# A change to a kernel

A Trainium2 kernel in raw Bass. Each change is traced through the code before it is run; then its result is given, and at the end why.

## The inputs

From the reference program:

~~~python
kernel_name = 'mk_cond_resid_d4_seqx_r4_c98ce7'
~~~

The reference program's inputs, by name, type and shape:

~~~text
x: float32 [32, 64, 1024]
itok_B_0_15: int32 [32]
itok_B_0_2: int32 [32]
itok_B_0_7: int32 [32]
L0_cond_weights: float32 [16, 64, 64]
L1_cond_W: float32 [1024, 1024]
L1_cond_lora_A: float32 [16, 1024, 16]
L1_cond_lora_B: float32 [16, 16, 1024]
L2_cond_W: float32 [1024, 1024]
L2_cond_lora_A: float32 [5, 1024, 32]
L2_cond_lora_B_w: float32 [1024, 32]
L3_cond_W: float32 [1024, 1024]
L3_cond_Wr: float32 [8, 1024]
L3_cond_A: float32 [8, 16, 1024]
L3_cond_B: float32 [8, 1024, 16]
~~~

## The kernel

This version passes the check below. Parts that the changes do not touch are left out, as marked.

~~~python
from contextlib import ExitStack
import concourse.bass as bass
from concourse import mybir
F32 = mybir.dt.float32
F32R = mybir.dt.float32r
I32 = mybir.dt.int32
U32 = mybir.dt.uint32
ALU = mybir.AluOpType
ACT = mybir.ActivationFunctionType
P = 128
BANK = 512
LANG_BIAS = 5.0
SCALE2 = 16 / 32
SCALE3 = 32.0 / 16.0
def cond_resid_kernel(nc, x, idx_adapter, idx_labeler, idx_language, w0, w1, a1, w2, a2, b2, w3, b3, out):
    B, T, D = out.shape
    _, NA, _, R1 = a1.shape
    _, NL, _, R2 = a2.shape
    E = w3.shape[2] - D - b3.shape[0]
    R3 = b3.shape[0] // E
    K = D // P
    PER = P // T
    NB = B // PER
    assert PER == 2 and K == 8 and D == 2 * BANK and E * R3 == P and NB % 2 == 0
    ER = E * R3
    C3 = ER + E
# ... lines 27 to 32 left out
    LORA = NA * R1 // P
    ROWS = LORA + K
# ... lines 35 to 39 left out
    ACC_A = 3 * (K + 1)
    ACC_B = 3 * ROWS
    def f32(ap):
        return ap.bitcast(F32)
    def above(engine, semaphore, value):
        if not isinstance(value, int) or value > 0:
            engine.wait_ge(semaphore, value)
# ... lines 47 to 57 left out
    def at(name, shape, dtype, offset):
        return nc.alloc_sbuf_tensor_at(name, shape, dtype, offset=offset)
# ... lines 60 to 64 left out
    EY = [Y0, Y0 + 8 * K * WIDTH[0], Y0 + 8 * K * (WIDTH[0] + WIDTH[1])]
    W2S = pair("w2s", [P, K, D], X0)
    KH = K // 2
    HALF = 4 * KH * BANK
    MR = [at("mr_left", [P, K, BANK], F32, X0 + 2 * HALF), at("mr_right", [P, K, BANK], F32, X0)]
    TR = [at(f"tr{n + 1}", [P, KH, BANK], F32, X0 + (4 + n) * HALF) for n in range(4)]
    LOW = dict(b11=X0 + 2 * HALF, b21=X0 + 3 * HALF, b22=X0 + HALF, **{f"t{n + 1}": X0 + (4 + n) * HALF for n in range(4)})
    HIGH = dict(b11=EY[2], t1=EY[2] + HALF, t2=EY[0], b21=EY[0] + HALF, t3=EY[0] + 2 * HALF,
                b22=EY[1], t4=EY[1] + HALF)
# ... lines 74 to 83 left out
    TBA = at("tba", [P, K, A2C], F32, Z0)
    TBC = at("tbc", [P, K, C3], F32, Z0 + 4 * K * A2C)
    W1T = [pair("w1t0", [P, K, P], Z0 + 27136), pair("w1t1", [P, K, P], Z0 + 18944)]
    raw = [at(f"raw{n}", [P, K, P], F32, R0 + 4096 * n) for n in range(2)]
# ... lines 88 to 92 left out
    def small(name, shape, dtype=F32):
        size = 4
        for n in shape[1:]:
            size *= n
        t = at(name, shape, dtype, q[0])
        q[0] += -(-size // 32) * 32
        return t
    ident = small("ident", [P, P])
    idx_a = small("idx_a", [1, B], I32)
    idx_l = small("idx_l", [1, B], I32)
    lang = small("lang", [P, B], I32)
    langf = small("langf", [P, NB])
    iota = small("iota", [P, E])
    bias = small("bias", [P, NB, E])
    lg = small("lg", [P, E])
    top = small("top", [P, 8])
    topi = small("topi", [P, 8], U32)
    topf = small("topf", [P, 2])
    ex = small("ex", [P, 1])
    den = small("den", [P, 1])
    gw = small("gw", [P, 2])
    gm = small("gm", [P, 2, E])
    gate = small("gate", [P, E])
    late = q[0]
    b2stage = small("b2stage", [SEG2, BANK], F32R)
    assert q[0] <= 229344
    q[0] = late
    XN = (small("xn_hi", [P, SC], F32R), small("xn_lo", [P, SC], F32R))
    GHT = [(small(f"ght{s}_hi", [P, P], F32R), small(f"ght{s}_lo", [P, P], F32R)) for s in range(2)]
    h1c = small("h1c", [P, 2 * SEG1], F32R)
    gh = at("gh", [P, E, R3], F32, q[0])
    h2c = small("h2c", [P, 4, R2], F32R)
    assert q[0] <= 229344
    S = pair("s", [P, K, SC], EY[2] + 2 * HALF)
    CS = pair("cs", [P, KH, P], EY[0] + 3 * HALF)
    B3 = pair("b3", [P, D], EY[1] + 2 * HALF)
    b3raw = at("b3raw", [P, D], F32, EY[1] + 2 * HALF + 4 * D)
    assert EY[1] + 2 * HALF + 8 * D <= EY[2] and EY[2] + 2 * HALF + 8 * K * SC <= Z0
    B1C = D + C3 + PER * R2
    after_a2 = Z0 + 4 * K * A2C
    DS = pair("ds", [P, KH, P], after_a2 + 4 * B1C)
# ... lines 134 to 137 left out
    tmp = small("tmp", [P, KH, P])
    h1T = [small(f"h1T{s}", [2 * SEG1, P], F32R) for s in range(2)]
    assert q[0] <= Z0 + 27136
    h2T = [at(f"h2T{s}", [SEG2, P], F32R, R0 + 11264 + 512 * s) for s in range(2)]
    XA = W1T[0]
    XB = pair("xb", [P, K, P], X0)
    ost = [at(f"ost{n}", [P, BANK], F32, a) for n, a in enumerate((after_a2 + 4 * B1C, after_a2 + 4 * B1C + 2048,
# ... lines 145 to 150 stand in the diff
    with ExitStack() as ctx:
        bank = [ctx.enter_context(nc.psum_tensor(f"bank{n}", [P, BANK], F32)) for n in range(8)]
        def sem(name):
            return ctx.enter_context(nc.semaphore(name))
        b1scr = nc.dram_tensor("b1scr", (NA, 3, R1, XC), F32).ap()
        b2scr = nc.dram_tensor("b2scr", (SEG2, D + C3), F32).ap()
# ... lines 157 to 163 left out
        s_raw = [sem(f"s_raw{n}") for n in range(2)]
        s_id = sem("s_id")
        s_cst = sem("s_cst")
# ... lines 167 to 179 left out
        s_acc = sem("s_acc")
        s_acch = sem("s_acch")
        s_accl = sem("s_accl")
        s_b2st = sem("s_b2st")
# ... lines 184 to 188 left out
        s_b2s = sem("s_b2s")
        s_b3 = sem("s_b3")
        s_b3h = sem("s_b3h")
        s_b3l = sem("s_b3l")
        s_bd = sem("s_bd")
        s_bdc = sem("s_bdc")
        s_s0h = sem("s_s0h")
        s_s0l = sem("s_s0l")
# ... lines 197 to 202 stand in the diff
        s_oph = sem("s_oph")
        s_opl = sem("s_opl")
        s_sel = sem("s_sel")
        s_a1c = sem("s_a1c")
        s_z = sem("s_z")
# ... lines 208 to 210 left out
        s_wide = sem("s_wide")
        s_cp = sem("s_cp")
        s_add = sem("s_add")
        s_xmh = sem("s_xmh")
        s_xml = sem("s_xml")
        s_small = sem("s_small")
# ... lines 217 to 223 left out
        s_dc = sem("s_dc")
        s_top = sem("s_top")
        s_ex = sem("s_ex")
        s_gh = sem("s_gh")
        s_mix = sem("s_mix")
        s_y = sem("s_y")
        s_ya = sem("s_ya")
        s_yd = sem("s_yd")
        s_st = [sem(f"s_st{n}") for n in range(4)]
        NP = NB // 2
        LAST = ROWS - 1 - LORA
# ... lines 235 to 248 stand in the diff
            if c == 0:
                places.append((F3C, WIDTH[0], b1scr_rows[:, :, :, D + A2COL[0]:XC]))
            return places
        TILES = ((0, 0), (0, 1), (1, 1), (1, 0))
        BA, BB, BC, BD_, YB, RT = 0, 1, 2, 3, 4, 6
        Z1, Z2 = slice(SC, SC + P), slice(SC + P, SC + 2 * P)
# ... lines 255 to 271 left out
        def _(sp):
# ... lines 273 to 300 left out
            def store_lora(r):
                dst = b1scr[r * P // R1:(r + 1) * P // R1]
# ... lines 303 to 382 left out
        def _(pool):
# ... lines 384 to 388 left out
            def add_identities(items):
                for kind, n in items:
# ... lines 391 to 400 left out
                    nc.gpsimd.tensor_tensor(blk, blk, ident[:, :], ALU.add).then_inc(s_diag, 1)
            def store_b2(m):
                c = ORDER[m]
                pool.wait_ge(s_accl, (K + 1) * (m + 1))
                pool.dma_start(b2scr[:, COLUMN[c]:COLUMN[c] + WIDTH_A[c]], f32(b2stage[:, 0:WIDTH_A[c]])).then_inc(s_b2st, 16)
# ... lines 406 to 413 left out
            def diagonal(b, s, free):
                pool.wait_ge(s_w0[s], 16 * b + 32 - 16 * s)
                nc.gpsimd.tensor_tensor(bdraw[s][:, :], bdraw[s][:, :], ident[:, :], ALU.add).then_inc(s_bdc, 1)
                there, spare = held(pool, 2 * b + 1), held(pool, free)
                pool.wait_ge(s_id, 2)
                above(pool, s_mix, spare)
                pool.wait_ge(s_bdc, there)
# ... lines 421 to 431 stand in the diff
                for at_, n, src in chosen:
                    nc.gpsimd.tensor_copy(S[0][:, :, at_:at_ + n], src).then_inc(s_a1c, 1)
                pool.wait_ge(s_id, 2)
                pool.wait_ge(s_a1c, there)
                for at_, n, src in chosen:
                    nc.gpsimd.tensor_tensor(S[1][:, :, at_:at_ + n], src, f32(S[0][:, :, at_:at_ + n]), ALU.subtract).then_inc(s_sel, 1)
            def combine(out_, a, b, op):
                return nc.gpsimd.tensor_tensor(out_, a, b, op).then_inc(s_tr, 1)
            def right_of(n, k):
                b12, b21, b22 = MR[1][:, k, :], MR[0][:, KH + k, :], MR[1][:, KH + k, :]
                if n == 2:
                    pool.wait_ge(s_tr, formed(1, k))
                    combine(TR[1][:, k, :], b22, TR[0][:, k, :], ALU.subtract)
                elif n == 3:
                    combine(TR[2][:, k, :], b22, b12, ALU.subtract)
                else:
                    pool.wait_ge(s_tr, formed(2, k))
                    combine(TR[3][:, k, :], b21, TR[1][:, k, :], ALU.subtract)
            def row_there(k):
                pool.wait_ge(s_ra, 4 * k + 4)
# ... lines 452 to 458 stand in the diff
                row_there(k)
                if k < KH:
                    combine(TR[0][:, k, :], MR[1][:, k, :], MR[0][:, k, :], ALU.subtract)
                else:
                    for n in (3, 2, 4):
                        right_of(n, k - KH)
# ... lines 465 to 503 stand in the diff
        @block.scalar
        def _(act):
            def g_hi(n):
# ... lines 507 to 513 left out
                nc.scalar.activation(G[c][0][:, k, :], graw[c][:, k, :], ACT.Copy).then_inc(s_g3h, 1)
            def w1_hi(r, u):
                if not (isinstance(r, int) and r == 0):
                    act.wait_ge(s_acc, ACC_A + 3 * (r - 1))
                if isinstance(r, int) and r < LORA:
                    act.wait_ge(s_raw[u], 16)
                else:
                    act.wait_ge(s_diag1, r - LORA + 1)
                nc.scalar.activation(W1T[u][0][:, :, :], raw[u][:, :, :], ACT.Copy).then_inc(s_w1h, 1)
# ... lines 523 to 536 left out
            for m, c in enumerate(ORDER):
                w = WIDTH_A[c]
                for ob in range(K + 1):
                    for g in BETWEEN.get((m, ob), ()):
                        g_hi(g)
                    if m == 2 and ob in (1, 2):
                        part = A2PART[ob - 1]
# ... lines 544 to 563 left out
            def rows_raw(r, u, chunks=(1, 2)):
                row = bass.ds(r - LORA, 1)
# ... lines 566 to 583 left out
            def split_hi(name, ks):
                nc.scalar.activation(MO[name][0][:, ks, :], RAWOF[name][:, ks, :], ACT.Copy).then_inc(s_mh, 1)
            def operand_hi(dst, src):
                nc.scalar.activation(dst, src, ACT.Copy).then_inc(s_oph, 1)
            def left_hi(p):
                act.wait_ge(s_raw[0], 16 * p + 16 * (ROWS // 2 + 1))
                above(act, s_add, 3 * p)
                operand_hi(XA[0][:, :, :], raw[0][:, :, :])
            def xn_hi(b, to):
                act.wait_ge(s_nar, b + 1)
                above(act, s_small, 3 * b - 2)
                nc.scalar.activation(XN[0][:, :], bank[to][:, 0:SC], ACT.Copy).then_inc(s_xnh, 1)
            def h1_t(b, s):
                act.wait_ge(s_th, 2 * b + 1)
                nc.scalar.activation(h1T[s][:, :], bank[RT + s][0:2 * SEG1, Z1], ACT.Copy).then_inc(s_hts, 1)
            def h2_t(b, s):
                act.wait_ge(s_th, 2 * b + 2)
                nc.scalar.activation(h2T[s][:, :], bank[RT + s][0:SEG2, Z2], ACT.Copy).then_inc(s_hts, 1)
            def ght_hi(b, s):
                act.wait_ge(s_tg, b + 1)
                nc.scalar.activation(GHT[s][0][:, :], bank[RT + s][:, Z1], ACT.Copy).then_inc(s_ghh, 1)
            def exp_of(b):
                act.wait_ge(s_top, b + 1)
# ... lines 607 to 659 stand in the diff
                h2_t(b1, 1)
                if not last:
                    left_hi(p + 1)
                act.wait_ge(s_wide, made + PRODUCT["p3"])
                xm_hi(1, bank[BD_])
                exp_of(b1)
# ... lines 666 to 701 stand in the diff
        @block.vector
        def _(dve):
            V = nc.vector
            def lo(dst, src, hi, signal):
                V.tensor_tensor(dst, src, f32(hi), ALU.subtract).then_inc(signal, 1)
# ... lines 707 to 713 left out
            V.memset(ex[:, :], 0.0).then_inc(s_tab, 1)
# ... lines 715 to 721 left out
            V.memset(f32(B2X[1][:, :, R2:2 * R2]), 0.0).then_inc(s_b2l, 1)
            n = 0
            for m, c in enumerate(ORDER):
                w = WIDTH_A[c]
                for ob in range(K + 1):
                    for g in BETWEEN.get((m, ob), ()):
                        g_lo(g)
                    if m == 2 and ob in (1, 2):
                        part = A2PART[ob - 1]
# ... lines 731 to 753 left out
            def rows_raw(r, u):
                row = bass.ds(r - LORA, 1)
                w = D - 2 * F3C
                dve.wait_ge(s_id, 2)
                dve.wait_ge(s_acc, 3 * r + (ACC_A + 1))
                for dst, lo_, n in ((TBC[:, row, :], w, C3), (TBA[:, row, 0:3 * R2], w + C3, 3 * R2), (MR[1][:, row, 2 * F3C - BANK:BANK], 0, w)):
                    V.tensor_copy(dst.rearrange("p a n -> p (a n)"), stage_bank(u, 0)[:, lo_:lo_ + n]).then_inc(s_rd, 1)
# ... lines 761 to 787 left out
            def split_lo(name, ks, hi_count):
                dve.wait_ge(s_mh, hi_count)
                lo(MO[name][1][:, ks, :], RAWOF[name][:, ks, :], MO[name][0][:, ks, :], s_ml)
            def operand_lo(dst, src, hi, count):
                dve.wait_ge(s_oph, count)
                lo(dst, src, hi, s_opl)
            def left_lo(p):
                operand_lo(XA[1][:, :, :], raw[0][:, :, :], XA[0][:, :, :], OPS * p + 1)
            def xn_lo(b, to):
                dve.wait_ge(s_xnh, b + 1)
                lo(XN[1][:, :], bank[to][:, 0:SC], XN[0][:, :], s_xnl)
            def xm_lo(slot, src, count):
                dve.wait_ge(s_xmh, count)
                lo(XM[slot][1], src[:, :], XM[slot][0], s_xml)
            def ght_lo(b, s):
                dve.wait_ge(s_ghh, b + 1)
                lo(GHT[s][1][:, :], bank[RT + s][:, Z1], GHT[s][0][:, :], s_ghl)
            STEPS = 13
            NARROW_STEPS = 2
            class Steps:
                def __init__(self, b, at_):
                    self.b, self.n = b, at_
                def then(self, ins):
                    ins.then_inc(s_dc, 1)
                    self.n += 1
                def hold(self):
                    dve.wait_ge(s_dc, self.n)
            def first_low_rank(b, s, steps):
# ... lines 816 to 825 left out
            def second_low_rank(b, s, steps):
# ... lines 827 to 837 left out
            def route(b, s, steps):
# ... lines 839 to 844 left out
                V.max(top[:, :], lg[:, :]).then_inc(s_top, 1)
# ... lines 846 to 850 left out
            def gates(b, s, steps):
# ... lines 852 to 858 left out
                steps.hold()
                for m in range(2):
                    steps.then(V.tensor_scalar(gm[:, m, :], iota[:, :], topf[:, m:m + 1], gw[:, m:m + 1], ALU.is_equal, ALU.mult))
                steps.hold()
                steps.then(V.tensor_tensor(gate[:, :], gm[:, 0, :], gm[:, 1, :], ALU.add))
# ... lines 864 to 913 stand in the diff
                xm_lo(1, bank[BD_], 4 * p + 2)
                gates(b1, 1, steps)
# ... lines 916 to 948 stand in the diff
            def product(to, ob, c, ks):
                w = WIDTH_A[c]
                for k in ks:
# ... lines 952 to 981 left out
            def rows(r, u):
                for j, c in enumerate(ORDER):
                    if j == 0:
                        pe.wait_ge(s_w1l, r + 1)
                    if isinstance(r, int) and r == 0:
                        pe.wait_ge(s_accl, ACC_A - 2 + j)
                    elif isinstance(r, int) and LORA <= r < 2 + LORA:
                        pe.wait_ge(s_accl, ACC_A + 3 * (r - 2) + j + 1)
                    elif not isinstance(r, int):
                        if j == 0:
                            pe.wait_ge(s_rd, 3 * r + (3 - 3 * (2 + LORA)))
                        else:
                            pe.wait_ge(s_ra, 4 * r + (2 * j - 4 * (2 + LORA)))
# ... lines 995 to 998 left out
                    ins.then_inc(s_acc, 1)
            pe.wait_ge(s_a2l, 2)
            for r in range(2 + LORA):
                rows(r, r % 2)
            with pe.Fori(1 + LORA // 2, ROWS // 2) as i:
                rows(2 * i, 0)
# ... lines 1005 to 1010 stand in the diff
                        ins = nc.tensor.matmul(bank[to][:, 0:SC], left[a][:, k, :], S[z][:, k, :], start=(k == 0 and (a, z) == TERMS[0]),
                                               stop=(k == K - 1 and (a, z) == TERMS[-1]), skip_group_check=True)
                ins.then_inc(s_nar, 1)
            LEFT = dict(p1=(XA, 0), p5=(CS, 0), p6=(DS, 0), p2=(XA, KH), p7=(CS, 0), p3=(XB, 0), p4=(XB, KH))
            RIGHT = dict(p1="b11", p5="t1", p6="t2", p2="b21", p7="t3", p3="b22", p4="t4")
            TO = dict(p1=BA, p5=BC, p6=BB, p2=BA, p7=BB, p3=BD_, p4=BB)
            OPENS = ("p1", "p5", "p6")
            def part(name, lo_, hi_):
# ... lines 1019 to 1023 left out
                if hi_ == 3 * KH:
                    ins.then_inc(s_wide, 1)
            def mixed(b, s):
                pe.wait_ge(s_bd, b + 1)
                pe.wait_ge(s_xnl, b + 1)
                for a, z in TERMS:
                    ins = nc.tensor.matmul(bank[RT + s][:, 0:SC], BD[s][a][:, :], XN[z][:, :], start=(a, z) == TERMS[0],
                                           stop=(a, z) == TERMS[-1], skip_group_check=True)
                ins.then_inc(s_small, 1)
            def h1_across(b, s):
                pe.wait_ge(s_h1c, 2 * b + 2)
                nc.tensor.matmul(bank[RT + s][0:2 * SEG1, Z1], f32(h1c[:, :]), ident[:, :], is_transpose=True, start=False, stop=True,
                                 skip_group_check=True).then_inc(s_th, 1)
            def h1_into(b, s, p):
                pe.wait_ge(s_hts, 2 * b + 1)
                pe.wait_ge(s_b1s[s], 64 * p + 64)
                nc.tensor.matmul(bank[RT + s][:, 0:C3 + PER * R2], h1T[s][:, :], b1s[s][:, D:], start=False, stop=True,
                                 skip_group_check=True).then_inc(s_small, 1)
            def h2_across(b, s):
                pe.wait_ge(s_h2c, 2 * b + 2)
                nc.tensor.matmul(bank[RT + s][0:SEG2, Z2], f32(h2c[:, :, :]).rearrange("p m r -> p (m r)"), ident[:, :], is_transpose=True,
                                 start=False, stop=True, skip_group_check=True).then_inc(s_th, 1)
            def h2_into(b, s):
                pe.wait_ge(s_hts, 2 * b + 2)
                nc.tensor.matmul(bank[RT + s][:, 0:C3], h2T[s][:, :], b2s[:, D:D + C3], start=False, stop=True,
                                 skip_group_check=True).then_inc(s_small, 1)
            def gated_across(b, s):
                pe.wait_ge(s_gh, b + 1)
                nc.tensor.transpose(bank[RT + s][:, Z1], gh[:, :, :].rearrange("p e r -> p (e r)"), ident[:, :]).then_inc(s_tg, 1)
            def tile(p, n, first, last):
# ... lines 1054 to 1061 left out
                ins.then_inc(s_mix, 1)
                nc.tensor.matmul(to[:, :], h1T[s][:, :], b1s[s][:, cols], start=False, stop=False, skip_group_check=True)
                nc.tensor.matmul(to[:, :], h2T[s][:, :], b2s[:, cols], start=False, stop=False, skip_group_check=True)
                pe.wait_ge(s_ghl, 2 * p + s + 1)
                if first and n == 0:
                    pe.wait_ge(s_b3l, 1)
# ... lines 1068 to 1139 stand in the diff
_OUTS = [((32, 64, 1024), "float32")]
def lay_out(x, itok_B_0_15, itok_B_0_2, itok_B_0_7, L0_cond_weights, L1_cond_W, L1_cond_lora_A, L1_cond_lora_B,
            L2_cond_W, L2_cond_lora_A, L2_cond_lora_B_w, L3_cond_W, L3_cond_Wr, L3_cond_A, L3_cond_B):
    import numpy as _np
# ... lines 1144 to 1147 left out
    D = x.shape[2]
# ... lines 1149 to 1178 left out
~~~

## The check

Each version is built for the chip and then run in the instruction-level simulator with its race detector on. The run must end, and the outputs must be finite and agree with the reference within bounds. A version can fail by a data race, a semaphore race, a deadlock, NaN or inf, wrong values, a read of memory that it has not written, or a refusal by the build. The simulator fills memory that was never written with NaN and refuses most reads of bytes that still belong to an earlier tile.

## Change 1, to the kernel above

~~~diff
--- before.py
+++ after.py
@@ -145,6 +145,7 @@
                                                                  X0 + 2048, X0 + 6144))]
     def wide(t):
         return t.rearrange("p k n -> p (k n)")
+    sum0 = at("sum0", [P, KH, P], F32, after_a2 + 4 * B1C + 2048)
     held_p1 = at("held_p1", [P, BANK], F32, Z0 + 27136)
     held_p5 = at("held_p5", [P, BANK], F32, Z0 + 27136 + 4096)
     XM = [[wide(CS[z][:, :, :]) for z in range(2)], [wide(XB[z][:, 0:KH, :]) for z in range(2)]]
@@ -197,6 +198,7 @@
         s_ra = sem("s_ra")
         s_rd = sem("s_rd")
         s_tr = sem("s_tr")
+        s_trd = sem("s_trd")
         s_mh = sem("s_mh")
         s_ml = sem("s_ml")
         s_sum = sem("s_sum")
@@ -235,14 +237,14 @@
         OPS = 6
         PRODUCTS = 7
         PRODUCT = {n: i + 1 for i, n in enumerate(("p1", "p5", "p6", "p2", "p7", "p3", "p4"))}
-        SPLIT_HI = {n: i + 1 for i, n in enumerate(("b11", "t1", "t2a", "b21a", "t3a", "t2b", "b21b", "t3b", "b22", "t4"))}
-        SPLIT_LO = {n: i + 1 for i, n in enumerate(("b11", "t1a", "t2a", "b21a", "t1b", "t2b", "b21b", "t3a", "t3b", "b22", "t4"))}
+        SPLIT_HI = {n: i + 1 for i, n in enumerate(("b11", "t1", "t2a", "b21a", "t2b", "b21b", "t3a", "t3b", "b22", "t4"))}
+        SPLIT_LO = {n: i + 1 for i, n in enumerate(("b11", "t1a", "t2a", "t1b", "t2b", "b21a", "b21b", "t3a", "t3b", "b22", "t4"))}
+        BACK_SUM = {n: i + 1 for i, n in enumerate(("t2", "t4", "t3"))}
         FRONT, BACK, WHOLE = slice(0, KH - 1), slice(KH - 1, KH), slice(0, KH)
         def formed(combination, k):
             if combination == 1:
                 return k + 1
-            n = KH + 3 * k
-            return n + (dict(t3=1, t2=2, t4=3) if k < KH - 1 else dict(t2=1, t4=2, t3=3))[f"t{combination}"]
+            return KH + 3 * k + dict(t3=1, t2=2, t4=3)[f"t{combination}"]
         def in_place(b1scr_rows, c):
             runs = [(0, WIDTH[2])] if c == 2 else [(0, F3C)]
             places = [(lo, hi, b1scr_rows[:, :, :, COLUMN[c] + lo:COLUMN[c] + hi]) for lo, hi in runs]
@@ -421,11 +423,12 @@
                 nc.gpsimd.tensor_copy(BD[s][0][:, :], bdraw[s][:, :]).then_inc(s_bdc, 1)
                 pool.wait_ge(s_bdc, 2 * b + 2)
                 nc.gpsimd.tensor_tensor(BD[s][1][:, :], bdraw[s][:, :], f32(BD[s][0][:, :]), ALU.subtract).then_inc(s_bd, 1)
-            def select(b):
+            def choose(b):
                 a = [pool.value_load(idx_a[0:1, bass.ds(PER * b + h, 1)], min_val=0, max_val=NA - 1) for h in range(PER)]
                 l = [pool.value_load(idx_l[0:1, bass.ds(PER * b + h, 1)], min_val=0, max_val=NL - 1) for h in range(PER)]
-                chosen = [(C3 + h * R2, R2, TBA[:, :, bass.ds(l[h] * R2, R2)]) for h in range(PER)] \
+                return [(C3 + h * R2, R2, TBA[:, :, bass.ds(l[h] * R2, R2)]) for h in range(PER)] \
                     + [(C3 + PER * R2 + h * R1, R1, a1raw[:, bass.ds(a[h], 1), :, :].rearrange("p a k r -> p (a k) r")) for h in range(PER)]
+            def take(b, chosen):
                 free, there = held(pool, b), held(pool, 4 * b + 4)
                 pool.wait_ge(s_id, 2)
                 above(pool, s_nar, free)
@@ -452,7 +455,7 @@
                 pool.wait_ge(s_rd, 3 * k + 3)
             def first_sum(p):
                 pool.wait_ge(s_raw[1], 16 * p + 16 * (ROWS // 2 + 1))
-                above(pool, s_opl, OPS * p)
+                pool.wait_ge(s_opl, OPS * p)
                 nc.gpsimd.tensor_tensor(tmp[:, :, :], raw[1][:, 0:KH, :], raw[1][:, KH:K, :], ALU.add).then_inc(s_sum, 1)
             pool.wait_ge(s_b1st, 16 * 12 * LORA)
             for k in range(K - 1):
@@ -465,39 +468,45 @@
             pool.wait_ge(s_idx, 48)
             pool.wait_ge(s_bdz, 2)
             pool.wait_ge(s_a1, 16)
+            r11, r12, r21, r22 = [raw[n // 2][:, n % 2 * KH:(n % 2 + 1) * KH, :] for n in range(4)]
+            pool.wait_ge(s_raw[1], 16 * (ROWS // 2 + 1))
+            nc.gpsimd.tensor_tensor(sum0[:, :, :], r21, r22, ALU.add).then_inc(s_sum, 1)
             diagonal(0, 0, 0)
             diagonal(1, 1, 0)
+            chosen = choose(0)
             pool.wait_ge(s_acc, ACC_A + ACC_B - 2)
             pool.wait_ge(s_rd, 3 * LAST + 2)
             pool.wait_ge(s_ra, 4 * LAST + 2)
-            select(0)
-            row_there(LAST)
-            right_of(2, KH - 1)
+            take(0, chosen)
+            pool.wait_ge(s_raw[0], 16 * (ROWS // 2 + 1))
+            pool.wait_ge(s_opl, 2)
+            nc.gpsimd.tensor_tensor(sum0[:, :, :], sum0[:, :, :], r11, ALU.subtract).then_inc(s_sum, 1)
             pool.wait_ge(s_acc, ACC_A + ACC_B)
-            first_sum(0)
-            right_of(4, KH - 1)
+            pool.wait_ge(s_sum, 2)
+            nc.gpsimd.tensor_tensor(tmp[:, :, :], r12, sum0[:, :, :], ALU.subtract).then_inc(s_sum, 1)
             nc.gpsimd.memset(f32(b1s[0][:, D + C3:]), 0.0).then_inc(s_b1z, 1)
             pool.wait_ge(s_s0l, 1)
             nc.gpsimd.memset(f32(b1s[1][:, D + C3:]), 0.0).then_inc(s_b1z, 1)
-            right_of(3, KH - 1)
+            take(1, choose(1))
+            pool.wait_ge(s_opl, 4)
+            nc.gpsimd.tensor_tensor(r21, r11, r21, ALU.subtract).then_inc(s_sum, 1)
+            def next_blocks(p):
+                take(2 * p + 2, choose(2 * p + 2))
+                first_sum(p + 1)
+                take(2 * p + 3, choose(2 * p + 3))
+                diagonal(2 * p + 2, 0, 4 * p + 2)
+                diagonal(2 * p + 3, 1, 4 * p + 4)
+            next_blocks(0)
             def pair_sums(p, last):
-                r11, r12, r21 = raw[0][:, 0:KH, :], raw[0][:, KH:K, :], raw[1][:, 0:KH, :]
                 pool.wait_ge(s_raw[0], 16 * p + 16 * (ROWS // 2 + 1))
                 pool.wait_ge(s_opl, OPS * p + 2)
                 nc.gpsimd.tensor_tensor(tmp[:, :, :], tmp[:, :, :], r11, ALU.subtract).then_inc(s_sum, 1)
-                if isinstance(p, int) and p == 0:
-                    select(1)
                 pool.wait_ge(s_opl, OPS * p + 3)
                 nc.gpsimd.tensor_tensor(tmp[:, :, :], r12, tmp[:, :, :], ALU.subtract).then_inc(s_sum, 1)
                 pool.wait_ge(s_opl, OPS * p + 4)
                 nc.gpsimd.tensor_tensor(r21, r11, r21, ALU.subtract).then_inc(s_sum, 1)
                 if not last:
-                    select(2 * p + 2)
-                    first_sum(p + 1)
-                    select(2 * p + 3)
-                    diagonal(2 * p + 2, 0, 4 * p + 2)
-                    diagonal(2 * p + 3, 1, 4 * p + 4)
-            pair_sums(0, False)
+                    next_blocks(p)
             with pool.Fori(1, NP - 1) as p:
                 pair_sums(p, False)
             pair_sums(NP - 1, True)
@@ -607,53 +616,103 @@
                 nc.scalar.activation(ex[:, :], top[:, 0:1], ACT.Exp, bias=top[:, 1:2], scale=-1.0).then_inc(s_ex, 1)
             def xm_hi(slot, src):
                 nc.scalar.activation(XM[slot][0], src[:, :], ACT.Copy).then_inc(s_xmh, 1)
+            def held_back(p, name, dst, src):
+                act.wait_ge(s_wide, PRODUCTS * p + PRODUCT[name])
+                nc.scalar.activation(dst[:, :], src[:, :], ACT.Copy).then_inc(s_cp, 1)
+            def last_tiles_hi(p):
+                act.wait_ge(s_add, 3 * p + 3)
+                act.wait_ge(s_mix, 4 * p + 1)
+                xm_hi(0, bank[BC])
+                act.wait_ge(s_y, 4 * p + 1)
+                nc.scalar.activation(ost[0][:, :], bank[YB][:, :], ACT.Copy).then_inc(s_ya, 1)
+                act.wait_ge(s_wide, PRODUCTS * p + PRODUCT["p4"])
+                act.wait_ge(s_mix, 4 * p + 2)
+                xm_hi(1, bank[BB])
+                act.wait_ge(s_y, 4 * p + 3)
+                nc.scalar.activation(ost[2][:, :], bank[YB][:, :], ACT.Copy).then_inc(s_ya, 1)
+            def first_pair_hi():
+                act.wait_ge(s_acc, ACC_A + ACC_B - 2)
+                act.wait_ge(s_ra, 4 * KH)
+                act.wait_ge(s_rd, 3 * KH)
+                split_hi("b11", WHOLE)
+                act.wait_ge(s_tr, formed(1, KH - 1))
+                split_hi("t1", WHOLE)
+                rows_raw(ROWS - 1, 1, [1])
+                act.wait_ge(s_sum, 1)
+                operand_hi(CS[0][:, :, :], sum0[:, :, :])
+                act.wait_ge(s_rd, 3 * LAST + 1)
+                nc.scalar.activation(S[0][:, :, 0:C3], TBC[:, :, :], ACT.Copy).then_inc(s_s0h, 1)
+                act.wait_ge(s_tr, formed(2, KH - 2))
+                split_hi("t2", FRONT)
+                rows_raw(ROWS - 1, 1, [2])
+                act.wait_ge(s_ra, 4 * LAST)
+                split_hi("b21", FRONT)
+                act.wait_ge(s_trd, BACK_SUM["t2"])
+                split_hi("t2", BACK)
+                act.wait_ge(s_ra, 4 * LAST + 4)
+                split_hi("b21", BACK)
+                split_hi("t3", FRONT)
+                act.wait_ge(s_trd, BACK_SUM["t3"])
+                split_hi("t3", BACK)
+                act.wait_ge(s_sum, 2)
+                operand_hi(DS[0][:, :, :], sum0[:, :, :])
+                act.wait_ge(s_raw[1], 16 * (ROWS // 2 + 1))
+                operand_hi(XB[0][:, :, :], raw[1][:, :, :])
+                act.wait_ge(s_b2st, 16 * 3)
+                xn_hi(0, YB)
+                held_back(0, "p1", held_p1, bank[BA])
+                held_back(0, "p5", held_p5, bank[BC])
+                h1_t(0, 0)
+                act.wait_ge(s_rd, 3 * LAST + 3)
+                split_hi("b22", WHOLE)
+                h2_t(0, 0)
+                act.wait_ge(s_sum, 4)
+                operand_hi(CS[0][:, :, :], r21)
+                xn_hi(1, YB)
+                operand_hi(XB[0][:, 0:KH, :], tmp[:, :, :])
+                act.wait_ge(s_trd, BACK_SUM["t4"])
+                split_hi("t4", WHOLE)
+                h1_t(1, 1)
+                exp_of(0)
+                act.wait_ge(s_wide, PRODUCT["p7"])
+                xm_hi(0, bank[BA])
+                act.wait_ge(s_b3, 16)
+                nc.scalar.activation(B3[0][:, :], b3raw[:, :], ACT.Copy).then_inc(s_b3h, 1)
+                h2_t(1, 1)
+                left_hi(1)
+                act.wait_ge(s_wide, PRODUCT["p3"])
+                xm_hi(1, bank[BD_])
+                ght_hi(0, 0)
+                exp_of(1)
+                xn_hi(2, YB + 1)
+                ght_hi(1, 1)
+                last_tiles_hi(0)
             def pair_hi(p, last):
                 b0, b1 = 2 * p, 2 * p + 1
-                first = isinstance(p, int) and p == 0
                 made = PRODUCTS * p
                 act.wait_ge(s_sum, 4 * p + 1)
-                if not first:
-                    act.wait_ge(s_mix, 4 * p - 1)
+                act.wait_ge(s_mix, 4 * p - 1)
                 operand_hi(CS[0][:, :, :], tmp[:, :, :])
-                if first:
-                    act.wait_ge(s_tr, formed(2, KH - 1))
-                    split_hi("t2", BACK)
-                    split_hi("b21", BACK)
+                h1_t(b0, 0)
                 act.wait_ge(s_sum, 4 * p + 2)
-                if not first:
-                    act.wait_ge(s_st[0], 16 * p)
-                    act.wait_ge(s_st[1], 16 * p)
+                act.wait_ge(s_st[0], 16 * p)
+                act.wait_ge(s_st[1], 16 * p)
                 operand_hi(DS[0][:, :, :], tmp[:, :, :])
-                h1_t(b0, 0)
-                act.wait_ge(s_wide, made + PRODUCT["p1"])
-                nc.scalar.activation(held_p1[:, :], bank[BA][:, :], ACT.Copy).then_inc(s_cp, 1)
+                held_back(p, "p1", held_p1, bank[BA])
                 act.wait_ge(s_raw[1], 16 * p + 16 * (ROWS // 2 + 1))
-                if first:
-                    act.wait_ge(s_tr, formed(3, KH - 1))
-                else:
-                    act.wait_ge(s_mix, 4 * p)
-                    act.wait_ge(s_st[2], 16 * p)
-                    act.wait_ge(s_st[3], 16 * p)
+                act.wait_ge(s_mix, 4 * p)
+                act.wait_ge(s_st[2], 16 * p)
+                act.wait_ge(s_st[3], 16 * p)
                 operand_hi(XB[0][:, :, :], raw[1][:, :, :])
-                if first:
-                    split_hi("t3", BACK)
                 h2_t(b0, 0)
-                act.wait_ge(s_wide, made + PRODUCT["p5"])
-                nc.scalar.activation(held_p5[:, :], bank[BC][:, :], ACT.Copy).then_inc(s_cp, 1)
+                held_back(p, "p5", held_p5, bank[BC])
                 act.wait_ge(s_sum, 4 * p + 4)
-                operand_hi(CS[0][:, :, :], raw[1][:, 0:KH, :])
-                if first:
-                    split_hi("b22", WHOLE)
+                operand_hi(CS[0][:, :, :], r21)
                 exp_of(b0)
                 xn_hi(b1, YB)
                 act.wait_ge(s_sum, 4 * p + 3)
                 operand_hi(XB[0][:, 0:KH, :], tmp[:, :, :])
-                if first:
-                    split_hi("t4", WHOLE)
                 ght_hi(b0, 0)
-                if first:
-                    act.wait_ge(s_b3, 16)
-                    nc.scalar.activation(B3[0][:, :], b3raw[:, :], ACT.Copy).then_inc(s_b3h, 1)
                 h1_t(b1, 1)
                 act.wait_ge(s_wide, made + PRODUCT["p7"])
                 xm_hi(0, bank[BA])
@@ -666,36 +725,11 @@
                 if not last:
                     xn_hi(b0 + 2, YB + 1)
                 ght_hi(b1, 1)
-                act.wait_ge(s_add, 3 * p + 3)
-                act.wait_ge(s_mix, 4 * p + 1)
-                xm_hi(0, bank[BC])
-                act.wait_ge(s_y, 4 * p + 1)
-                nc.scalar.activation(ost[0][:, :], bank[YB][:, :], ACT.Copy).then_inc(s_ya, 1)
-                act.wait_ge(s_wide, made + PRODUCT["p4"])
-                act.wait_ge(s_mix, 4 * p + 2)
-                xm_hi(1, bank[BB])
-                act.wait_ge(s_y, 4 * p + 3)
-                nc.scalar.activation(ost[2][:, :], bank[YB][:, :], ACT.Copy).then_inc(s_ya, 1)
-            act.wait_ge(s_acc, ACC_A + ACC_B - 2)
-            act.wait_ge(s_ra, 4 * KH)
-            act.wait_ge(s_rd, 3 * KH)
-            split_hi("b11", WHOLE)
-            act.wait_ge(s_tr, formed(1, KH - 1))
-            split_hi("t1", WHOLE)
-            act.wait_ge(s_rd, 3 * LAST + 1)
-            nc.scalar.activation(S[0][:, :, 0:C3], TBC[:, :, :], ACT.Copy).then_inc(s_s0h, 1)
-            rows_raw(ROWS - 1, 1, [1])
+                last_tiles_hi(p)
+            r21 = raw[1][:, 0:KH, :]
+            act.wait_ge(s_acc, ACC_A + ACC_B - 3)
             left_hi(0)
-            act.wait_ge(s_tr, formed(2, KH - 2))
-            split_hi("t2", FRONT)
-            act.wait_ge(s_ra, 4 * LAST)
-            act.wait_ge(s_rd, 3 * LAST)
-            split_hi("b21", FRONT)
-            split_hi("t3", FRONT)
-            rows_raw(ROWS - 1, 1, [2])
-            act.wait_ge(s_b2st, 16 * 3)
-            xn_hi(0, YB)
-            pair_hi(0, False)
+            first_pair_hi()
             with act.Fori(1, NP - 1) as p:
                 pair_hi(p, False)
             pair_hi(NP - 1, True)
@@ -864,50 +898,105 @@
                 steps.hold()
                 V.tensor_tensor(gh[:, :, :], nar[:, 0:ER].rearrange("p (e r) -> p e r", e=E),
                                 gate[:, :].unsqueeze(2).to_broadcast([P, E, R3]), ALU.mult).then_inc(s_gh, 1)
-            def pair_lo(p, last):
-                b0, b1 = 2 * p, 2 * p + 1
-                first = isinstance(p, int) and p == 0
-                made, ops = PRODUCTS * p, OPS * p
-                steps = Steps(p, 2 * STEPS * p)
-                operand_lo(CS[1][:, :, :], tmp[:, :, :], CS[0][:, :, :], ops + 2)
-                if first:
-                    dve.wait_ge(s_tr, formed(4, KH - 1))
-                    split_lo("t2", BACK, SPLIT_HI["t2b"])
-                first_low_rank(b0, 0, steps)
-                operand_lo(DS[1][:, :, :], tmp[:, :, :], DS[0][:, :, :], ops + 3)
-                if first:
-                    split_lo("b21", BACK, SPLIT_HI["b21b"])
-                second_low_rank(b0, 0, steps)
-                operand_lo(XB[1][:, :, :], raw[1][:, :, :], XB[0][:, :, :], ops + 4)
-                if first:
-                    dve.wait_ge(s_tr, formed(3, KH - 1))
-                    split_lo("t3", FRONT, SPLIT_HI["t3a"])
-                route(b0, 0, steps)
-                operand_lo(CS[1][:, :, :], raw[1][:, 0:KH, :], CS[0][:, :, :], ops + 5)
-                dve.wait_ge(s_wide, made + PRODUCT["p6"])
+            def sum_p1(p):
+                dve.wait_ge(s_wide, PRODUCTS * p + PRODUCT["p6"])
                 dve.wait_ge(s_cp, 2 * p + 1)
                 V.tensor_tensor(bank[BB][:, :], bank[BB][:, :], held_p1[:, :], ALU.add).then_inc(s_add, 1)
-                if first:
-                    split_lo("t3", BACK, SPLIT_HI["t3b"])
+            def sum_p5(p):
                 dve.wait_ge(s_add, 3 * p + 1)
                 dve.wait_ge(s_cp, 2 * p + 2)
                 V.tensor_tensor(bank[BD_][:, :], bank[BB][:, :], held_p5[:, :], ALU.add).then_inc(s_add, 1)
+            def sum_p7(p):
+                dve.wait_ge(s_wide, PRODUCTS * p + PRODUCT["p7"])
+                V.tensor_tensor(bank[BC][:, :], bank[BB][:, :], held_p5[:, :], ALU.add).then_inc(s_add, 1)
+            def last_tiles_lo(p):
+                xm_lo(0, bank[BC], 4 * p + 3)
+                xm_lo(1, bank[BB], 4 * p + 4)
+                for n in (1, 3):
+                    dve.wait_ge(s_y, 4 * p + n + 1)
+                    V.tensor_copy(ost[n][:, :], bank[YB + 1][:, :]).then_inc(s_yd, 1)
+            def back_sum(n, a, b):
+                row = slice(KH - 1, KH)
+                V.tensor_tensor(TR[n - 1][:, row, :], a, b, ALU.subtract).then_inc(s_trd, 1)
+            def first_pair_lo(steps):
+                left_lo(0)
+                rows_raw(ROWS - 1, 1)
+                dve.wait_ge(s_tr, formed(1, KH - 1))
+                split_lo("b11", WHOLE, SPLIT_HI["b11"])
+                dve.wait_ge(s_tr, formed(2, KH - 2))
+                split_lo("t1", FRONT, SPLIT_HI["t1"])
+                operand_lo(CS[1][:, :, :], sum0[:, :, :], CS[0][:, :, :], 2)
+                dve.wait_ge(s_s0h, 1)
+                lo(S[1][:, :, 0:C3], TBC[:, :, :], S[0][:, :, 0:C3], s_s0l)
+                dve.wait_ge(s_tr, formed(4, KH - 2))
+                split_lo("t2", FRONT, SPLIT_HI["t2a"])
+                b12, b22, b21 = MR[1][:, KH - 1:KH, :], MR[1][:, K - 1:K, :], MR[0][:, K - 1:K, :]
+                dve.wait_ge(s_ra, 4 * LAST + 4)
+                dve.wait_ge(s_rd, 3 * LAST + 3)
+                back_sum(2, b22, TR[0][:, BACK, :])
+                dve.wait_ge(s_trd, BACK_SUM["t2"])
+                split_lo("t1", BACK, SPLIT_HI["t1"])
+                back_sum(4, b21, TR[1][:, BACK, :])
+                back_sum(3, b22, b12)
+                dve.wait_ge(s_trd, BACK_SUM["t4"])
+                split_lo("t2", BACK, SPLIT_HI["t2b"])
+                split_lo("b21", FRONT, SPLIT_HI["b21a"])
+                dve.wait_ge(s_sum, 3)
+                operand_lo(DS[1][:, :, :], sum0[:, :, :], DS[0][:, :, :], 3)
+                split_lo("b21", BACK, SPLIT_HI["b21b"])
+                operand_lo(XB[1][:, :, :], raw[1][:, :, :], XB[0][:, :, :], 4)
+                dve.wait_ge(s_b2st, 16 * 3)
+                V.memset(f32(h1c[:, :]), 0.0).then_inc(s_z, 1)
+                xn_lo(0, YB)
+                dve.wait_ge(s_z, 1)
+                dve.wait_ge(s_cst, E + 4)
+                first_low_rank(0, 0, steps)
+                split_lo("t3", FRONT, SPLIT_HI["t3a"])
+                second_low_rank(0, 0, steps)
+                sum_p1(0)
+                split_lo("t3", BACK, SPLIT_HI["t3b"])
+                sum_p5(0)
+                operand_lo(CS[1][:, :, :], r21, CS[0][:, :, :], 5)
+                split_lo("b22", WHOLE, SPLIT_HI["b22"])
+                xn_lo(1, YB)
+                operand_lo(XB[1][:, 0:KH, :], tmp[:, :, :], XB[0][:, 0:KH, :], 6)
+                first_low_rank(1, 1, steps)
+                split_lo("t4", WHOLE, SPLIT_HI["t4"])
+                route(0, 0, steps)
+                sum_p7(0)
+                gates(0, 0, steps)
+                second_low_rank(1, 1, steps)
+                xm_lo(0, bank[BA], 1)
+                dve.wait_ge(s_b3h, 1)
+                lo(B3[1][:, :], b3raw[:, :], B3[0][:, :], s_b3l)
+                left_lo(1)
+                xm_lo(1, bank[BD_], 2)
+                ght_lo(0, 0)
+                route(1, 1, steps)
+                gates(1, 1, steps)
+                xn_lo(2, YB + 1)
+                ght_lo(1, 1)
+                last_tiles_lo(0)
+            def pair_lo(p, last, steps):
+                b0, b1 = 2 * p, 2 * p + 1
+                ops = OPS * p
+                operand_lo(CS[1][:, :, :], tmp[:, :, :], CS[0][:, :, :], ops + 2)
+                first_low_rank(b0, 0, steps)
+                operand_lo(DS[1][:, :, :], tmp[:, :, :], DS[0][:, :, :], ops + 3)
+                second_low_rank(b0, 0, steps)
+                operand_lo(XB[1][:, :, :], raw[1][:, :, :], XB[0][:, :, :], ops + 4)
+                route(b0, 0, steps)
+                operand_lo(CS[1][:, :, :], r21, CS[0][:, :, :], ops + 5)
                 gates(b0, 0, steps)
-                if first:
-                    split_lo("b22", WHOLE, SPLIT_HI["b22"])
+                sum_p1(p)
+                sum_p5(p)
                 xn_lo(b1, YB)
                 operand_lo(XB[1][:, 0:KH, :], tmp[:, :, :], XB[0][:, 0:KH, :], ops + 6)
                 first_low_rank(b1, 1, steps)
                 ght_lo(b0, 0)
-                if first:
-                    split_lo("t4", WHOLE, SPLIT_HI["t4"])
                 second_low_rank(b1, 1, steps)
-                dve.wait_ge(s_wide, made + PRODUCT["p7"])
-                V.tensor_tensor(bank[BC][:, :], bank[BB][:, :], held_p5[:, :], ALU.add).then_inc(s_add, 1)
+                sum_p7(p)
                 xm_lo(0, bank[BA], 4 * p + 1)
-                if first:
-                    dve.wait_ge(s_b3h, 1)
-                    lo(B3[1][:, :], b3raw[:, :], B3[0][:, :], s_b3l)
                 route(b1, 1, steps)
                 if not last:
                     left_lo(p + 1)
@@ -916,33 +1005,12 @@
                 if not last:
                     xn_lo(b0 + 2, YB + 1)
                 ght_lo(b1, 1)
-                xm_lo(0, bank[BC], 4 * p + 3)
-                xm_lo(1, bank[BB], 4 * p + 4)
-                for n in (1, 3):
-                    dve.wait_ge(s_y, 4 * p + n + 1)
-                    V.tensor_copy(ost[n][:, :], bank[YB + 1][:, :]).then_inc(s_yd, 1)
-            rows_raw(ROWS - 1, 1)
-            dve.wait_ge(s_tr, formed(1, KH - 1))
-            split_lo("b11", WHOLE, SPLIT_HI["b11"])
-            dve.wait_ge(s_tr, formed(2, KH - 2))
-            split_lo("t1", FRONT, SPLIT_HI["t1"])
-            dve.wait_ge(s_s0h, 1)
-            lo(S[1][:, :, 0:C3], TBC[:, :, :], S[0][:, :, 0:C3], s_s0l)
-            left_lo(0)
-            dve.wait_ge(s_tr, formed(4, KH - 2))
-            split_lo("t2", FRONT, SPLIT_HI["t2a"])
-            split_lo("b21", FRONT, SPLIT_HI["b21a"])
-            dve.wait_ge(s_b2st, 16 * 3)
-            V.memset(f32(h1c[:, :]), 0.0).then_inc(s_z, 1)
-            dve.wait_ge(s_tr, formed(2, KH - 1))
-            split_lo("t1", BACK, SPLIT_HI["t1"])
-            xn_lo(0, YB)
-            dve.wait_ge(s_z, 1)
-            dve.wait_ge(s_cst, E + 4)
-            pair_lo(0, False)
+                last_tiles_lo(p)
+            r21 = raw[1][:, 0:KH, :]
+            first_pair_lo(Steps(0, 0))
             with dve.Fori(1, NP - 1) as p:
-                pair_lo(p, False)
-            pair_lo(NP - 1, True)
+                pair_lo(p, False, Steps(p, 2 * STEPS * p))
+            pair_lo(NP - 1, True, Steps(NP - 1, 2 * STEPS * (NP - 1)))
         @block.tensor
         def _(pe):
             TERMS = ((0, 0), (0, 1), (1, 0))
@@ -1005,6 +1073,8 @@
                 rows(2 * i + 1, 1)
             def narrow(b, left, to):
                 pe.wait_ge(s_sel, 4 * b + 4)
+                if isinstance(b, int) and b == 0:
+                    pe.wait_ge(s_s0l, 1)
                 above(pe, s_xnl, b)
                 for k in range(K):
                     for a, z in TERMS:
@@ -1068,72 +1138,109 @@
                 for a, z in TERMS:
                     ins = nc.tensor.matmul(to[:, :], GHT[s][a][:, :], B3[z][:, cols], start=False, stop=(a, z) == TERMS[-1], skip_group_check=True)
                 ins.then_inc(s_y, 1)
+            def first_pair_products():
+                def there(split):
+                    pe.wait_ge(s_ml, SPLIT_LO[split])
+                part("p1", 0, 12)
+                pe.wait_ge(s_opl, 2)
+                there("t1a")
+                part("p5", 0, 9)
+                there("t1b")
+                part("p5", 9, 12)
+                narrow(0, XA, YB)
+                pe.wait_ge(s_opl, 3)
+                there("t2b")
+                part("p6", 0, 5)
+                mixed(0, 0)
+                part("p6", 5, 11)
+                h1_across(0, 0)
+                part("p6", 11, 12)
+                pe.wait_ge(s_cp, 1)
+                there("b21b")
+                part("p2", 0, 5)
+                h1_into(0, 0, 0)
+                part("p2", 5, 12)
+                pe.wait_ge(s_opl, 4)
+                h2_across(0, 0)
+                narrow(1, XB, YB)
+                pe.wait_ge(s_b2s, 16)
+                h2_into(0, 0)
+                pe.wait_ge(s_add, 2)
+                pe.wait_ge(s_opl, 5)
+                there("t3b")
+                part("p7", 0, 6)
+                mixed(1, 1)
+                part("p7", 6, 12)
+                pe.wait_ge(s_opl, 6)
+                there("b22")
+                h1_across(1, 1)
+                part("p3", 0, 6)
+                h1_into(1, 1, 0)
+                part("p3", 6, 12)
+                pe.wait_ge(s_add, 3)
+                there("t4")
+                h2_across(1, 1)
+                part("p4", 0, 8)
+                gated_across(0, 0)
+                h2_into(1, 1)
+                part("p4", 8, 12)
+                pe.wait_ge(s_opl, 7)
+                narrow(2, XA, YB + 1)
+                tile(0, 0, True, False)
+                gated_across(1, 1)
+                for n in range(1, 4):
+                    tile(0, n, True, False)
             def pair_products(p, last):
                 b0, b1 = 2 * p, 2 * p + 1
-                first = isinstance(p, int) and p == 0
-                def there(split):
-                    if first:
-                        pe.wait_ge(s_ml, SPLIT_LO[split])
-                there("b11")
                 part("p1", 0, 5)
                 mixed(b0, 0)
                 part("p1", 5, 11)
                 h1_across(b0, 0)
                 part("p1", 11, 12)
                 pe.wait_ge(s_opl, OPS * p + 2)
-                there("t1b")
-                part("p5", 0, 3)
+                part("p5", 0, 4)
                 h1_into(b0, 0, p)
-                part("p5", 3, 11)
+                part("p5", 4, 11)
                 h2_across(b0, 0)
                 part("p5", 11, 12)
                 pe.wait_ge(s_opl, OPS * p + 3)
-                there("t2b")
                 part("p6", 0, 4)
-                if first:
-                    pe.wait_ge(s_b2s, 16)
                 h2_into(b0, 0)
                 part("p6", 4, 12)
                 pe.wait_ge(s_opl, OPS * p + 4)
                 narrow(b1, XB, YB)
                 pe.wait_ge(s_cp, 2 * p + 1)
-                there("b21b")
-                part("p2", 0, 6)
+                part("p2", 0, 9)
                 mixed(b1, 1)
-                part("p2", 6, 12)
+                part("p2", 9, 12)
                 gated_across(b0, 0)
                 pe.wait_ge(s_add, 3 * p + 2)
                 pe.wait_ge(s_opl, OPS * p + 5)
-                there("t3b")
-                part("p7", 0, 1)
+                part("p7", 0, 3)
                 h1_across(b1, 1)
-                part("p7", 1, 6)
+                part("p7", 3, 8)
                 h1_into(b1, 1, p)
-                part("p7", 6, 12)
+                part("p7", 8, 12)
                 pe.wait_ge(s_opl, OPS * p + 6)
-                there("b22")
-                part("p3", 0, 2)
+                part("p3", 0, 3)
                 h2_across(b1, 1)
-                part("p3", 2, 8)
+                part("p3", 3, 9)
                 h2_into(b1, 1)
-                part("p3", 8, 12)
+                part("p3", 9, 12)
                 pe.wait_ge(s_add, 3 * p + 3)
-                there("t4")
                 part("p4", 0, 12)
                 if not last:
                     pe.wait_ge(s_opl, OPS * p + 7)
                     narrow(b0 + 2, XA, YB + 1)
                 gated_across(b1, 1)
                 for n in range(4):
-                    tile(p, n, first, last)
+                    tile(p, n, False, last)
             pe.wait_ge(s_rd, 3 * LAST + 3)
             pe.wait_ge(s_ra, 4 * LAST + 2)
             pe.wait_ge(s_ml, SPLIT_LO["b11"])
-            pe.wait_ge(s_s0l, 1)
             pe.wait_ge(s_opl, 1)
             nc.tensor.matmul(bank[BD_][:, :], XA[0][:, 0, :], MO["b11"][0][:, 0, :], start=True, stop=True, skip_group_check=True)
-            narrow(0, XA, YB)
-            pair_products(0, False)
+            first_pair_products()
             with pe.Fori(1, NP - 1) as p:
                 pair_products(p, False)
             pair_products(NP - 1, True)
~~~

### Trace

1. Hunks in order.
- `sum0` is new, 2048 bytes at `after_a2 + 4 * B1C + 2048`.
- New semaphore `s_trd`. `SPLIT_HI`, `SPLIT_LO` and `formed` are reordered, and `BACK_SUM` is new.
- Pool: `select` becomes `choose` and `take`. The pair-0 sums go through `sum0`, and the last-row `right_of` calls go.
- Scalar: `first_pair_hi` is split out, with `left_hi(0)` first.
- Vector: `first_pair_lo` is split out. It takes the last-row sums (`back_sum`) and a new order of low-rank, route and gate steps.
- Tensor: `first_pair_products` has a new order. `narrow(0)` moves behind p1 and p5, and part boundaries move in the steady pairs.

2. Does `sum0` land on live bytes? `DS` is a pair at `after_a2 + 4 * B1C` with 2048-byte halves, so `sum0` is `DS[1]` if the pair is contiguous (`pair` is left out). Pool writes r21+r22 (s_sum 1). Scalar and vector split it into `CS` (s_opl 2). Pool waits `s_opl, 2` and subtracts r11 (s_sum 2), then forms tmp (s_sum 3). Vector waits `s_sum, 3` before `operand_lo(DS[1], sum0, ...)`, which is in place with equal addresses. Ordered.

3. s_sum counts: 1, 2, 3, then r21 makes 4, and `first_sum(1)` makes 5. The steady wait at p=1 is 4*1+1 = 5, which agrees. s_oph and s_opl run left 1, CS 2, DS 3, XB 4, CS 5, XB 6, `left(1)` 7, and PE's waits 2 to 7 match those producers.

4. Split counts. Scalar issues b11, t1, t2a, b21a, t2b, b21b, t3a, t3b, b22, t4, which is `SPLIT_HI`. Vector issues b11, t1a, t2a, t1b, t2b, b21a, b21b, t3a, t3b, b22, t4, which is `SPLIT_LO`.

5. In-place lows: `LOW` puts b11, b21, b22 and each t over its own raw bytes. The t1 back low follows the wait for `BACK_SUM["t2"]`. The t2 and b21 back lows follow `BACK_SUM["t4"]`. The b22 low waits s_mh 9, behind scalar's wait for `BACK_SUM["t3"]`. Front rows of t4 need s_tr 13; vector's `formed(4, KH - 2)` precedes every s_trd increment, so scalar inherits it. XB covers b12 at X0, and its high is written after the t3 wait. No fault here.

6. `narrow(0, XA, YB)` now follows p1, while `held_p1` overwrites the first half of `XA[0]`. Could the copy overtake narrow? `xn_hi(0, YB)` stands before `held_back(0, "p1", ...)` on scalar and waits s_nar 1. Closed. `left_hi(0)` waits ACC_A+ACC_B-3, the end of the last row that uses `W1T[0]`.

7. XB reuse: `narrow(1)` reads original XB. `xn_hi(1)` waits s_nar 2 before `operand_hi(XB[0][:, 0:KH, :], tmp)`. Pool overwrites r21 only after s_opl 4. CS is rewritten after `held_back` p5. Sound.

8. Cross-engine walk to block 1. `mixed(0)` needs s_xnl 1, and vector reaches it without needing later PE work. `h1_across(0)`, `h1_t(0)`, `h1_into(0)`, `second_low_rank(0)`, `h2_across(0)`, `narrow(1)`, `h2_into(0)` chain forward. `mixed(1)` needs s_xnl 2, which follows s_nar 2. No cycle so far. s_th, s_hts and s_small keep block order.

9. What about the small buffers, now that vector's order is `first_low_rank(1)`, `route(0)`, `gates(0)`, `second_low_rank(1)`? The allocation reads `gh = at("gh", [P, E, R3], F32, q[0])` and then `h2c = small("h2c", [P, 4, R2], F32R)`. `small` places at the same `q[0]`, so gh and h2c share bytes from their first address; gh is E*R3 = 128 floats.

10. Who touches those bytes? `gates(b)` writes gh and raises s_gh; `gated_across(b)` on PE reads it. h2c is read by `h2_across(b)` after s_h2c 2b+2. Its writer is in the omitted lines, by name and place `second_low_rank`. In the old pair, vector ran `gates(b0)`, `first_low_rank(b1)`, `ght_lo(b0)`, `second_low_rank(b1)`. `ght_lo` waits s_ghh, behind `ght_hi`, which waits s_tg from `gated_across(b0)`. That chain kept h2c(1) from overwriting gh(0), and the steady `pair_lo` still has it.

11. In `first_pair_lo` the lines are `gates(0, 0, steps)`, `second_low_rank(1, 1, steps)`, and only later `ght_lo(0, 0)`. The protecting chain is behind the overwrite. PE agrees with the bad order: `h2_across(1, 1)`, `part("p4", 0, 8)`, `gated_across(0, 0)`. `h2_across(1)` waits s_h2c 4, so h2c(1) is already written before `gated_across(0)` reads gh(0). On every schedule the transpose takes block 1's h2 values as block 0's gated values.

12. Could a hidden wait rescue it? If the omitted `second_low_rank` waited for s_tg 1, vector would wait on `gated_across(0)`, which PE reaches only after `h2_across(1)`, which needs that same vector step: a deadlock. The old order made such a wait unnecessary. Either way the version cannot be right.

13. How would it show first without a hidden wait? gates(0) writes gh with only `.then_inc(s_gh, 1)`, not counted by `steps`, and no `hold` stands between it and the first step of `second_low_rank(1, 1, steps)`. Nothing printed on vector waits for s_gh before the h2c writes. The wait that block 1's second step must have, on `h1_into(1)`, comes through h1T and b1s and depends on nothing in gh. Two vector writes to the same bytes therefore stand with no completion between them. The Trainium skill's vector page says the DRAIN is not a data-visibility fence, though its measurement is for read-after-write. This kernel itself puts `dve.wait_ge(s_z, 1)` between the h1c memset and the step that refills h1c. The read by PE is ordered behind both writes, so values alone would be wrong if the detector accepted same-engine write order.

14. Remaining places. `gates(1)` follows `ght_lo(0)`, and `route(1)` follows `h2_into(1)`, so its gh write is safe. `left_hi(1)` waits s_add 3. `next_blocks(0)` keeps the old order of takes and diagonals. The omitted route and low-rank lines could hold step constants; not guessed at.

15. Weighing: one certain fault, the shared gh/h2c bytes in the first pair. It should be met first as an unordered overwrite of gh by h2c, before any output can be compared. Wrong values are the next most likely form, and a deadlock if a wait is hidden in the omitted lines. The forecast is a data race.

Verdict before the run: it fails with a data race (chance of passing: 4 in 100).

### Result

The version failed with a data race.

~~~text
RaceCondition: Single-core race (core 0)
WRITE(h2c_150) without proper synchronization with prior op WRITE(gh_149) which is DVE instruction #175, but this WRITE is only synchronized with DVE instructions through #174.
Prior Instruction I-2653 : DVE TensorTensor wait:S[s_dc]>=15 out=[dt.float32@gh_149_set:[[128, 128], [1, 128]]] in=[dt.float32@bank6_set:[[512, 128], [1, 128]], dt.float32@gate_140_set:[[8, 128], [1, 8], [0, 16]]] op=AluOpType.mult  update:S[s_gh]++1
Current Instruction I-2655 : DVE TensorScalarPtr wait:S[s_small]>=5 out=[dt.float32r@h2c_150_set:[[128, 64], [1, 96]]] in=[dt.float32@bank7_set+136:[[512, 64], [0, 3], [1, 32]], 0.5] op0=AluOpType.mult reverse0=False op1=AluOpType.bypass reverse1=False apply_transpose=False is_tensor_scalar_addr=False is_scalar_tensor_tensor=False is_tensor_tensor_scan=False negate_second_output=False  update:S[s_dc]++1
~~~

## Trying a fix

Steps 9 to 13 found this: `h2c_150` I-2655, waiting `s_small` 5, overwrites `gh_149` I-2653 of DVE #175, covered only through #174. A repair needs `gated_across(0, 0)` ahead of `h2_across(1, 1)` and a `s_tg` wait before `second_low_rank(1, 1)`; either alone leaves a deadlock or the race.

~~~diff
--- before.py
+++ after.py
@@ -966,4 +966,5 @@
                 sum_p7(0)
                 gates(0, 0, steps)
+                dve.wait_ge(s_tg, 1)
                 second_low_rank(1, 1, steps)
                 xm_lo(0, bank[BA], 1)
@@ -1180,7 +1181,7 @@
                 pe.wait_ge(s_add, 3)
                 there("t4")
+                gated_across(0, 0)
                 h2_across(1, 1)
                 part("p4", 0, 8)
-                gated_across(0, 0)
                 h2_into(1, 1)
                 part("p4", 8, 12)
~~~

The transpose waits `s_gh` 1, so `s_tg` 1 means that gh was written and read before h2c is refilled. `gates(0)` needs only p7, block 0's last product and `exp_of(0)`, all ahead of the moved transpose, so no cycle arises. The second `s_tg` increment comes after the new wait, through `gates(1)`. `s_th` and `s_small` keep their order. The main risk is a later fault in left-out lines that the first race hid. Chance of passing: 83 in 100.

The patched version passed the check.

The pass confirms the two edits together; neither was tested alone, and the patched version was not run on a chip. It cures the fault; vector's `second_low_rank(1, 1, steps)`, which ran before the transpose in the failing version, now waits for it. "A repair needs" is too strong: separate bytes for gh would do, if they fit in the buffer. "`gates(0)` needs only p7" is false: `first_low_rank(1, 1, steps)`, ahead of it, needs `mixed(1, 1)`, also earlier on PE.

## Why change 1 failed

Rule, from the code: two tensors on the same bytes need the first one's accesses, its last read included, ordered before the second one's write (a last read by the writing instruction itself, in place with equal addresses, aside). Before change 1, `ght_lo(b0, 0)` before `second_low_rank(b1, 1, steps)` supplied that order.

A chip would be harmed (not run): in the failing version PE runs `h2_across(1, 1)`, which needs block 1's h2c, before `gated_across(0, 0)` reads gh, so block 0's gated values are already overwritten.

The trace in hindsight. Steps 9 to 11 decided it, and they hold. Step 10 placed the h2c writer in omitted lines by name; the message's h2c write from bank7 fits that. Step 12's hidden wait for s_tg is settled: I-2655's printed wait is `s_small>=5`, and a wait for s_tg, which follows the read of gh, would have covered #175. Step 2's contiguous pair and step 14's omitted step constants rested on left-out lines; the patched version's pass shows no failure from them. The patched version still lets gh and h2c share bytes, but the transpose now reads gh first.

To carry over. When a change reorders steps on any engine, list tensors whose bytes overlap (here an `at(..., q[0])` followed by `small` at that `q[0]`), and check that the chain proving the first tensor's writes and reads done still stands before the second tensor's write.
